# A change to a kernel

A Trainium2 kernel in raw Bass. Each change is traced through the code before it is run; then its result is given, and at the end why.

## The inputs

The reference program's inputs, by name, type and shape:

~~~text
x: float32 [4, 256, 256]
ctx_768: float32 [4, 4096, 192]
mask_BxS2_bf1: bool [4, 4096]
mask_BxS_bf1: bool [4, 256]
L0_xattn_Wq: float32 [256, 256]
L0_xattn_Wk: float32 [192, 256]
L0_xattn_Wv: float32 [192, 256]
L0_xattn_Wo: float32 [256, 256]
L0_attn_Wq: float32 [256, 512]
L0_attn_Wk: float32 [256, 512]
L0_attn_Wv: float32 [256, 512]
L0_attn_Wo: float32 [512, 256]
L0_ffn_gate_W: float32 [8, 256]
L0_ffn_gate_b: float32 [8]
L0_ffn_wi_W: float32 [1024, 256]
L0_ffn_wi_b: float32 [1024]
L0_ffn_wo_W: float32 [256, 1024]
L0_ffn_wo_b: float32 [256]
L0_ffn_lora_A: float32 [8, 4, 256]
L0_ffn_lora_B: float32 [8, 1024, 4]
L1_xattn_Wq: float32 [256, 128]
L1_xattn_Wk: float32 [192, 128]
L1_xattn_Wv: float32 [192, 256]
L1_xattn_W_film_in: float32 [256, 512]
L1_xattn_b_film_in: float32 [512]
L1_xattn_W_film_out: float32 [256, 512]
L1_xattn_b_film_out: float32 [512]
L1_xattn_g_norm_in: float32 [256]
L1_xattn_b_norm_in: float32 [256]
L1_xattn_g_norm_out: float32 [256]
L1_xattn_b_norm_out: float32 [256]
L1_xattn_g_ffn: float32 [256]
L1_xattn_b_ffn: float32 [256]
L1_xattn_W1: float32 [256, 1024]
L1_xattn_b1: float32 [1024]
L1_xattn_W2: float32 [1024, 256]
L1_xattn_b2: float32 [256]
L1_xattn_log_dt: float32 [256]
L1_xattn_A_re: float32 [256, 64]
L1_xattn_A_im: float32 [256, 64]
L1_xattn_C_re: float32 [256, 64]
L1_xattn_C_im: float32 [256, 64]
L1_xattn_D_skip: float32 [256]
L1_xattn_mod_gate: float32 []
L1_attn_Wq: float32 [256, 256]
L1_attn_bq: float32 [256]
L1_attn_Wk: float32 [256, 256]
L1_attn_bk: float32 [256]
L1_attn_Wv: float32 [256, 256]
L1_attn_bv: float32 [256]
L1_attn_Wp: float32 [256, 256]
L1_attn_bp: float32 [256]
L1_ffn_weight: float32 [256, 256]
L1_ffn_bias: float32 [256]
L1_ffn_delta_w: float32 [256, 8]
L1_ffn_delta_act: float32 [1]
~~~

## The kernel

This version passes the check below. Parts that the changes do not touch are left out, as marked.

~~~python
from contextlib import ExitStack, nullcontext
import numpy as np
import concourse.bass as bass
from concourse import mybir
F32 = mybir.dt.float32
BF16 = mybir.dt.bfloat16
I32 = mybir.dt.int32
U8 = mybir.dt.uint8
ALU = mybir.AluOpType
ACT = mybir.ActivationFunctionType
AX = mybir.AxisListType
NB, T, D, NK, CD = 4, 256, 256, 4096, 192
# ... lines 13 to 25 left out
        self.sem, self.step, self.n, self.values, self.counted = sem, step, 0, {}, False
    def up(self, key=None):
        self.n += self.step
        if key is not None:
            assert not self.counted or self.values[key] == self.n, key
            self.values[key] = self.n
        return self.sem, self.step
    def at(self, key):
        return self.sem, self.values[key] if self.counted else 1
    def now(self):
        return self.sem, self.n
    def restart(self):
        self.n, self.counted = 0, True
class Slots:
    def __init__(self, aps):
        self.aps, self.where = aps, {}
        self.restart()
    def restart(self):
        n = len(self.aps)
        self.i, self.until, self.held = -1, [()] * n, [False] * n
    def take(self, key, *until, hold=False):
        n = len(self.aps)
        i = next(k % n for k in range(self.i + 1, self.i + 1 + n) if not self.held[k % n])
        free, self.until[i], self.held[i] = self.until[i], until, hold
        self.i = i
        self.where[key] = i
        return self.aps[i], free
    def release(self, key, *until):
        i = self.where[key]
        self.until[i], self.held[i] = until, False
    def at(self, key):
        return self.aps[self.where[key]]
# ... lines 58 to 66 left out
def woven(lengths, lag=0, depth=2):
    n, r, order = len(lengths), 0, []
    at = [0] * n
    while any(at[k] <= lengths[k] - 1 for k in range(n)):
        for k in range(n):
            ended = at[k] >= lengths[k]
            if ended or r < k * lag or k >= depth and at[k - depth] < lengths[k - depth]:
                continue
            order.append((k, at[k]))
            at[k] += 1
        r += 1
    return order
def mm(e, o, l, r, st, sp):
    return e.matmul(o, l, r, start=st, stop=sp, skip_group_check=True)
def acopy(e, o, i):
    return e.activation(o, i, ACT.Copy)
# ... lines 83 to 85 left out
def build(nc, dr, spec, out):
    ctx = ExitStack()
    with ctx:
        sigs = []
        held = {}
        def sig(name, step=1):
            s = Sig(ctx.enter_context(nc.semaphore(name)), step)
            sigs.append(s)
            return s
# ... lines 95 to 97 left out
        def sbt(c, name, shape, dt=F32):
            names[0] += 1
            return c.enter_context(nc.sbuf_tensor(f"{name}_{names[0]}", shape, dt))
# ... lines 101 to 113 left out
        X = sbt(ctx, "X", [128, 2 * NB, 256])
# ... lines 115 to 118 left out
        R = [ctx.enter_context(nc.psum_tensor(f"R{i}", [128, 1024], F32)) for i in range(3)]
        B2 = [ctx.enter_context(nc.psum_tensor(f"B{i}", [128, 512], F32)) for i in range(2)]
        t_const, cst = pack(ctx, "const")
        ident = cst["ident"]
        LC, LX = dsig("const"), dsig("x")
        FN = {k: sig("stage_end_" + k) for k in ("tensor", "vector", "scalar", "gpsimd")}
        def xrows(b):
            return X[:, 2 * b:2 * b + 2, :]
        def dram_rows(ap):
            return ap.rearrange("(a p) d -> p a d", p=128)
        def tr(e, o, i):
            n = i.shape[0]
            return e.transpose(o, i, ident[0:n, 0:n])
# ... lines 132 to 137 left out
        def norm_stats(e, i, src, S, key):
            for k in range(2):
                e.bn_stats(LNst[:, i, k, :], src[:, k, :]).then_inc(*S.up())
            e.wait_ge(*S.now())
            for k in range(2):
                e.bn_aggr(LNmv[:, i, k, :], LNst[:, i, k, :]).then_inc(*S.up())
            e.wait_ge(*S.now())
            e.tensor_scalar(LNve[:, i, :], LNmv[:, i, :, 1], 1e-5, None, ALU.add).then_inc(*S.up(key))
        def norm_root(e, i):
            return e.tensor_tensor(LNrs[:, i, :], LNve[:, i, :], cst["nhalf"], ALU.pow)
        def norm_apply(e, i, src, dst, S, key):
            for k in range(2):
                ins = e.tensor_scalar(dst[:, k, :], src[:, k, :], LNmv[:, i, k, 0:1], LNrs[:, i, k:k + 1], ALU.subtract, ALU.mult)
            ins.then_inc(*S.up(key))
# ... lines 152 to 157 left out
        def two(ap, a=2):
            return ap.rearrange("p (a t) -> p a t", a=a)
        def row2(v, n=256):
            return v.rearrange("p (o n) -> p o n", o=1).broadcast_to([128, 2, n])
# ... lines 162 to 673 left out
        def stage_hla(c):
# ... lines 675 to 685 left out
            def place(s):
                if s < 6:
                    return ("norm", "xt", "q", "k", "kn", "vn")[s], None
                if s < 26:
                    return "abcde"[(s - 6) % 5], (s - 6) // 5
                return ("f", "out", "add")[s - 26], 3
# ... lines 692 to 796 left out
            def scalar(e):
                for b, s in order:
                    XT, QT, WT, KN, VN, UT, UN, OT = (nb[nm, b % 2] for nm in ("XT", "QT", "WT", "KN", "VN", "UT", "UN", "OT"))
# ... lines 800 to 883 left out
        def stage_moe(c, x1a):
# ... lines 885 to 887 left out
            LG = [sbt(c, f"LG{i}", [128, 2, 40]) for i in range(2)]
            MXX = [sbt(c, f"MXX{i}", [128, 2, 8]) for i in range(2)]
            LM = [sbt(c, f"LM{i}", [128, 2, 32]) for i in range(2)]
# ... lines 891 to 900 left out
            M, V, S, NP, GZ, LW = sig("moe_product"), sig("moe_vector"), sig("moe_inter"), sig("moe_root"), sig("moe_zero"), dsig("w_moe")
# ... lines 902 to 1002 left out
            def scalar(e):
                for kind, *at in plan:
# ... lines 1005 to 1016 left out
                    elif kind == "s4d" and at[0] == "chunk":
                        ch, part = at[1:]
# ... lines 1019 to 1050 left out
            def vector(e):
# ... lines 1052 to 1072 left out
                for kind, *at in plan:
# ... lines 1074 to 1110 left out
                            e.tensor_copy(Z["w1"][0:64, :], Z["dr"][0:64, :]).then_inc(*V4.up())
                            e.tensor_scalar(Z["w1"][64:128, :], Z["di"][64:128, :], -1.0, None, ALU.mult).then_inc(*V4.up())
                            e.tensor_scalar(Z["w2"][0:64, :], Z["di"][0:64, :], -1.0, None, ALU.mult).then_inc(*V4.up())
                            e.tensor_scalar(Z["w2"][64:128, :], Z["dr"][64:128, :], -1.0, None, ALU.mult).then_inc(*V4.up("w2"))
                    elif kind == "s4d" and at[0] == "chunk":
                        ch, part = at[1:]
# ... lines 1117 to 1124 left out
                            e.tensor_tensor(bf["V"], bf["co"], bf["e"], ALU.mult).then_inc(*V4.up(("V", ch)))
# ... lines 1126 to 1141 left out
                    elif kind == "moe":
                        b, s = at
                        i = b % 2
                        xb, lg, mx, lm = xrows(b), LG[i], MXX[i], LM[i]
# ... lines 1146 to 1180 left out
            def gpsimd(e):
# ... lines 1182 to 1184 left out
                for kind, *at in plan:
# ... lines 1186 to 1188 left out
                    elif kind == "s4d" and at[0] == "chunk" and at[2] in (0, 1):
                        ch, part = at[1:]
# ... lines 1191 to 1214 left out
        def stage_x1a(c, x1a):
# ... lines 1216 to 1218 left out
            K1, MRT = OV[:, 0:NK], OV[:, NK:NK + NK // 2].bitcast(BF16)
            SC = [sbt(c, f"SC{i}", [128, 2, NK]) for i in range(2)]
# ... lines 1221 to 1223 left out
            AT = [sbt(c, f"AT{i}", [128, 4, 128]) for i in range(2)]
            QT = [sbt(c, f"QT{i}", [128, 256]) for i in range(2)]
            MV = sbt(c, "MV", [128, 2 * NB, 2])
            RSD = sbt(c, "RSD", [128, 2 * NB])
            XN = sbt(c, "XN", [128, 2, 256])
            XT = two(AT[0][:, :, :].rearrange("p a b -> p (a b)"))
# ... lines 1230 to 1232 left out
            SM = [sbt(c, f"SM{i}", [128, 2, 4]) for i in range(3)]
            ON1, NG1 = sbt(c, "ON1", [128, 1]), sbt(c, "NG1", [128, 1])
            ONB = sbt(c, "ONB", [128, 128], BF16)
            FI = [sbt(c, f"FI{i}", [1, 4], I32) for i in range(2)]
# ... lines 1237 to 1241 left out
            FLAG, NMAX, SUM, REC = range(4)
            NP = 4 * NB
            M, S, V, G = sig("x1_product"), sig("x1_copy"), sig("x1_select"), sig("x1_sum")
# ... lines 1245 to 1248 left out
            def place(p):
                return p // 4, p % 4 // 2, p % 2
# ... lines 1251 to 1264 left out
            def tensor(e):
# ... lines 1266 to 1286 left out
                def scores(p, ch):
                    b, k, hp = place(p)
                    cs = slice(ch * 512, ch * 512 + 512)
                    ps, free = ring.take(("s", p, ch), (S, ("sc", p, ch)))
                    for sg, kk in free:
                        e.wait_ge(*sg.at(kk))
                    if p % 4 == 0:
                        if ch == 0:
                            e.wait_ge(*S.at(("q", b)))
                            e.wait_ge(*MRD.at(b))
                        e.wait_ge(*KC1.at((b, ch)))
                    for n in range(2):
                        r = 32 * (2 * hp + n)
                        mm(e, ps[:, n * 512:n * 512 + 512], ONB[r:r + 1, :], MRT[r:r + 1, cs], True, False)
                    for n in range(2):
                        rows = slice(32 * (2 * hp + n), 32 * (2 * hp + n) + 32)
                        ins = mm(e, ps[:, n * 512:n * 512 + 512], QT[b % 2][rows, 128 * k:128 * k + 128], K1[rows, cs], False, True)
                    ins.then_inc(*M.up(("s", p, ch)))
                def turn(m, g):
                    ps, free = bank.take(("t", m, g), (S, ("t", m, g)))
                    for sg, k in free:
                        e.wait_ge(*sg.at(k))
                    if g == 0:
                        e.wait_ge(*summed(2 * m + 1))
                    for i in range(4):
                        ins = tr(e, ps[:, i * 128:i * 128 + 128], ACC[m % 2][:, (4 * g + i) * 128:(4 * g + i) * 128 + 128])
                    ins.then_inc(*M.up(("t", m, g)))
# ... lines 1314 to 1348 left out
            def scalar(e):
# ... lines 1350 to 1368 left out
                def turned(m, g):
                    if g >= 2 or m > 0:
                        e.wait_ge(*M.at(("c", m, g - 2) if g >= 2 else ("c", m - 1, g + 6)))
                    if (m, g) == (0, 0):
                        e.wait_ge(*M.at(("q", 0)))
                    if g == 4 and query(2 * m + 5) is not None:
                        e.wait_ge(*M.at(("q", query(2 * m + 5))))
                    e.wait_ge(*M.at(("t", m, g)))
                    acopy(e, AT[g % 2][:, :, :], two(bank.at(("t", m, g))[:, :], 4)).then_inc(*S.up(("t", m, g)))
# ... lines 1378 to 1408 left out
            def vector(e):
# ... lines 1410 to 1418 left out
                def mask(b):
# ... lines 1420 to 1435 left out
                    e.tensor_scalar(SM[p % 3][:, h, NMAX:NMAX + 1], t8[:, 0:1], -RS, None, ALU.mult).then_inc(*V.up(("nm", p, h)))
# ... lines 1437 to 1444 left out
                def check(p):
                    sc, t8, fi = SC[p % 2], T8[p % 2], FI[p % 2]
# ... lines 1447 to 1463 left out
                def select(p, h):
                    pm = PM[(2 * p + h) % 3]
                    e.scalar_tensor_tensor(pm[:, :], SC[p % 2][:, h, :], T8[p % 2][:, h, 31:32], pm[:, :], ALU.is_ge, ALU.mult,
                                           accum_out=SM[p % 3][:, h, SUM:SUM + 1]).then_inc(*V.up(("sel", p, h)))
                def add(p, h):
                    sm, acc = SM[p % 3], ACC[place(p)[1]]
                    rc = sm[:, h, REC:REC + 1]
# ... lines 1471 to 1486 left out
                e.tensor_scalar(RSD[:, :], MV[:, :, 1], 1e-5, None, ALU.add).then_inc(*QV.up("ve"))
# ... lines 1488 to 1511 left out
            def gpsimd(e):
# ... lines 1513 to 1515 left out
                for p in range(NP):
                    b, k, hp = place(p)
                    for h in range(2):
# ... lines 1519 to 1521 left out
                        rc = sm[:, h, REC:REC + 1]
# ... lines 1523 to 1572 left out
        def stage_x1b(c, late):
# ... lines 1574 to 1578 left out
            nb = {}
# ... lines 1580 to 1584 left out
            M, V, S, G, LC1 = sig("x1b_product"), sig("x1b_vector"), sig("x1b_copy"), sig("x1b_pool"), dsig("w_x1c")
            order = woven([14] * NB)
# ... lines 1587 to 1698 left out
            def vector(e):
# ... lines 1700 to 1704 left out
                for b, s in order:
                    i = b % 2
                    XN, FI, FO, u, CT2, XF, YF, TA, XQ, HN = (nb[nm, i] for nm in ("XN", "FI", "FO", "u", "CT2", "XF", "YF", "TA", "XQ", "HN"))
                    xb = xrows(b)
# ... lines 1709 to 1717 left out
                    elif s in (2, 3):
                        nm, dst = (("fin", FI), ("fout", FO))[s - 2]
# ... lines 1720 to 1730 left out
                    elif s == 5:
# ... lines 1732 to 1736 left out
                        e.wait_ge(*G.at(("yi", b)))
                        link(YF[:, im, :], YF[:, im, :], XQ, ALU.add, ("yf", b))
                    elif s == 6:
                        e.wait_ge(*M.at(("y", b)))
                        e.wait_ge(*G.at(("sk", b)))
                        e.tensor_tensor(u, two(bank.at(("y", b))[:, :]), CT2, ALU.add).then_inc(*V.up(("y", b)))
                        e.wait_ge(*G.at(("fout", b, 1)))
# ... lines 1744 to 1746 left out
                    elif s == 7:
                        e.wait_ge(*V.at(("xq", b)))
                        norm_stats(e, i, XQ, V, ("ve2", b))
                        e.wait_ge(*G.at(("rs2", b)))
                        norm_apply(e, i, XQ, HN, V, ("hn", b))
                    elif s == 8:
                        e.wait_ge(*V.at(("hn", b)))
                        e.tensor_tensor(HN, HN, row2(w["gf"]), ALU.mult).then_inc(*V.up())
                        link(HN, HN, row2(w["bf"]), ALU.add, ("hb", b))
                    elif s == 12:
                        e.wait_ge(*M.at(("h", b)))
                        e.tensor_tensor(XQ, two(bank.at(("h", b))[:, :]), XQ, ALU.add).then_inc(*V.up(("h", b)))
# ... lines 1759 to 1761 left out
                        e.wait_ge(*G.at(("rs3", b)))
                        norm_apply(e, i, XQ, HN, V, ("ho", b))
                    elif s == 13:
                        e.wait_ge(*V.at(("ho", b)))
                        e.tensor_tensor(HN, HN, row2(w["go"]), ALU.mult).then_inc(*V.up())
                        e.wait_ge(*G.at(("xb", b)))
                        link(xb, xb, HN, ALU.add, ("x", b))
            def gpsimd(e):
                for b, s in order:
                    i = b % 2
                    FI, FO, u, CT2, XF, YF = (nb[nm, i] for nm in ("FI", "FO", "u", "CT2", "XF", "YF"))
                    if s in (0, 1, 7, 12):
                        q = (0, 1, 7, 12).index(s)
                        e.wait_ge(*V.at((f"ve{q}", b)))
                        norm_root(e, i).then_inc(*G.up((f"rs{q}", b)))
                    elif s in (2, 3):
                        nm, dst = (("fin", FI), ("fout", FO))[s - 2]
                        e.wait_ge(*V.at((nm, b)))
                        for h in range(2):
                            part = dst[:, :, 256 * h:256 * h + 256]
                            e.tensor_scalar(part, part, w["mg"], 1.0, ALU.mult, ALU.mult if h else ALU.add).then_inc(*G.up((nm, b, h)))
                    elif s == 5:
                        e.wait_ge(*S.at(("xf", b)))
                        e.tensor_tensor(YF[:, im, :], XF[:, re, :], KF[:, im, :], ALU.mult).then_inc(*G.up(("yi", b)))
                        e.wait_ge(*M.at(("fout", b)))
                        e.tensor_tensor(CT2, u, row2(w["Dsk"]), ALU.mult).then_inc(*G.up(("sk", b)))
                    elif s == 13:
                        e.wait_ge(*V.at(("ho", b)))
                        e.tensor_tensor(xrows(b), xrows(b), row2(w["bo"]), ALU.add).then_inc(*G.up(("xb", b)))
            def sync(e):
                load(e, "x1c", t_x1c, LC1)
                for nm, (t, _) in late.items():
                    load(e, nm, t, LL[nm])
# ... lines 1795 to 1998 stand in the diff
            nb = {}
            for i in range(NB):
                for nm, sh in (("XN", [128, 2, 256]), ("XT", [128, 2, 256]), ("CQ", [128, 2, 256]), ("PW", [128, 2, 256]),
                               ("AM", [128, 2, 8]), ("SCL", [128, 2, 8]), ("RCP", [128, 2, 8]), ("MK", [128, 2, 8])):
                    nb[nm, i] = sbt(c, f"{nm}{i}", sh)
            WT = sbt(c, "WT", [128, 2, 256])
            EDA = sbt(c, "EDA", [128, 1])
            EDW = sbt(c, "EDW", [128, 16])
            M, V, S, NP = sig("q_product"), sig("q_vector"), sig("q_copy"), sig("q_root")
            order = [("w", s) for s in range(1, 5)] + woven([6] * NB, depth=NB)
            def tensor(e):
                for b, s in order:
                    if s == 4:
# ... lines 2012 to 2016 left out
                        transposes(e, ps, nb["CQ", i]).then_inc(*M.up(("xt", b)))
                    elif s == 5:
# ... lines 2019 to 2021 left out
                        e.wait_ge(*S.at(("xt", b)))
# ... lines 2023 to 2026 left out
            def scalar(e):
                e.wait_ge(*LL["qf"].at("qf"))
                for src, dst in (("da", EDA), ("dw", EDW)):
                    e.activation(dst[:, :], w[src], ACT.Tanh, scale=4.0).then_inc(*S.up())
                    e.wait_ge(*S.now())
                    e.activation(dst[:, :], dst[:, :], ACT.Exp, scale=0.5 * LN2).then_inc(*S.up(src))
                for b, s in order:
                    if s == 4:
                        e.wait_ge(*M.at(("xt", b)))
                        dst = WT if b == "w" else nb["XT", b]
                        acopy(e, dst[:, :, :], two(bank.at(("xt", b))[:, :])).then_inc(*S.up(("xt", b)))
            def vector(e):
# ... lines 2039 to 2047 left out
                for b, s in order:
                    i = 0 if b == "w" else b
                    XN, AM, SCL, RCP, MK, CQ, PW = (nb[nm, i] for nm in ("XN", "AM", "SCL", "RCP", "MK", "CQ", "PW"))
# ... lines 2051 to 2056 left out
                    elif s == 1:
                        if b == "w":
                            e.wait_ge(*LL["qf"].at("qf"))
# ... lines 2060 to 2101 left out
                    elif s == 5:
                        xb = xrows(b)
# ... lines 2104 to 2112 left out
                        e.tensor_tensor(xrows(b), xrows(b), row2(w["bias"]), ALU.add).then_inc(*NP.up(("x", b)))
# ... lines 2114 to 2120 left out
        LL = {nm: dsig("w_" + nm) for nm in ("a1", "qf")}
        KM1, KC1, KLD = sig("x1_key_product"), sig("x1_key_copy"), dsig("kernel")
        CT1 = [dsig(f"x1_ct{i}") for i in range(2)]
        OV = sbt(ctx, "OV", [128, 6144])
# ... lines 2125 to 2148 left out
        def vector(e):
            for n, st in enumerate(stages):
                st["vector"](e)
                if n < len(stages) - 1:
                    stage_end(e, "vector", n)
# ... lines 2154 to 2182 left out
def host_layout(I):
    f = np.float32
    z = lambda *s: np.zeros(s, f)
    def rows(wm, parts):
        k, n = wm.shape
        o = z(128, k // parts, n)
        o[:parts] = wm.reshape(k // parts, parts, n).transpose(1, 0, 2)
        return o
    def bcast(v):
        return np.repeat(v.reshape(1, -1), 128, axis=0)
    def padheads(wm):
        k = wm.shape[0]
        o = z(k, 16, 32)
        o[:, :, :16] = wm.reshape(k, 16, 16)
        return o.reshape(k, 512)
    def padrows(wm):
        n = wm.shape[1]
        o = z(16, 32, n)
        o[:, :16] = wm.reshape(16, 16, n)
        return o.reshape(512, n)
# ... lines 2203 to 2205 left out
    DA = np.where(df >= 0, gam ** np.maximum(df, 0), 0.0).astype(f)
    DM = np.where(df >= 1, gam ** np.maximum(df, 0), 0.0).astype(f)
    E17 = z(128, 128)
    for j in range(4):
        E17[32 * j + 16, 32 * j:32 * j + 32] = 1.0
    B16 = np.kron(np.eye(8, dtype=f), np.ones((16, 16), f))
    freq = 2 * np.pi * (g + 0.5) / 512.0
    Fm = np.concatenate([np.cos(np.outer(g, freq)), -np.sin(np.outer(g, freq))], axis=1).astype(f)
    Gm = (np.concatenate([np.cos(np.outer(freq, g)), -np.sin(np.outer(freq, g))], axis=0) * (4.0 / 512.0)).astype(f)
# ... lines 2215 to 2228 stand in the diff
    half = np.concatenate([np.ones((64, 1), f), np.zeros((64, 1), f)])
    packs["s4d"] = dict(ldt=bcast(I["L1_xattn_log_dt"]), Are=dup(I["L1_xattn_A_re"]), Aim=dup(I["L1_xattn_A_im"]),
                        Cre=dup(I["L1_xattn_C_re"]), Cim=dup(I["L1_xattn_C_im"]), q4=half * f(0.25), qpi=half * f(0.5 * np.pi),
                        lv=bcast(np.arange(16, dtype=f)), lu=bcast(16 * np.arange(16, dtype=f)), hpi=np.full((128, 1), 0.5 * np.pi, f))
    packs["x0"] = dict(Wq=rows(I["L0_xattn_Wq"], 128), Wk=rows(I["L0_xattn_Wk"], 96), Wv=rows(I["L0_xattn_Wv"], 96),
                       Wo=rows(padrows(I["L0_xattn_Wo"]), 128), E17=E17, B16=B16)
    packs["hla"] = dict(Wq=rows(I["L0_attn_Wq"], 128), Wk=rows(I["L0_attn_Wk"], 128), Wv=rows(I["L0_attn_Wv"], 128),
                        Wo=rows(I["L0_attn_Wo"], 128), DA=np.concatenate([DA, DA[:, :128]], axis=1),
# ... lines 2237 to 2245 left out
    x1 = {k: I["L1_xattn_" + k] for k in ("Wq", "Wk", "Wv", "W_film_in", "b_film_in", "W_film_out", "b_film_out", "g_norm_in",
                                          "b_norm_in", "g_norm_out", "b_norm_out", "g_ffn", "b_ffn", "W1", "b1", "W2", "b2",
                                          "D_skip", "mod_gate")}
    packs["x1a"] = dict(Wq=rows(x1["Wq"], 128), Wk=rows(x1["Wk"], 96))
    packs["x1b"] = dict(Wv=rows(x1["Wv"], 96), fin=rows(x1["W_film_in"], 128), finb=bcast(x1["b_film_in"]),
                        fout=rows(x1["W_film_out"], 128), foutb=bcast(x1["b_film_out"]), gi=bcast(x1["g_norm_in"]),
                        mg=bcast(x1["mod_gate"].reshape(1)), F=rows(Fm, 128), Gi=rows(Gm, 128))
    packs["x1c"] = dict(bi=bcast(x1["b_norm_in"]), go=bcast(x1["g_norm_out"]), bo=bcast(x1["b_norm_out"]), gf=bcast(x1["g_ffn"]),
# ... lines 2254 to 2266 stand in the diff
    for name, items in packs.items():
        off, views, cols = 0, {}, []
        for k, a in items.items():
            a = np.ascontiguousarray(a, f)
            views[k] = (off, a.shape[1:])
            off += int(np.prod(a.shape[1:]))
            cols.append(a.reshape(128, -1))
        arrays["pk_" + name] = np.ascontiguousarray(np.concatenate(cols, axis=1))
# ... lines 2275 to 2291 left out
~~~

## The check

Each version is built for the chip and then run in the instruction-level simulator with its race detector on. The run must end, and the outputs must be finite and agree with the reference within bounds. A version can fail by a data race, a semaphore race, a deadlock, NaN or inf, wrong values, a read of memory that it has not written, or a refusal by the build. The simulator fills memory that was never written with NaN and refuses most reads of bytes that still belong to an earlier tile.

## Change 1, to the kernel above

~~~diff
--- before.py
+++ after.py
@@ -1795,204 +1795,243 @@
             return dict(tensor=tensor, vector=vector, scalar=scalar, gpsimd=gpsimd, sync=sync, slots=(ring, bank))
         def stage_a1(c, views):
             w = views
-            ring, bank = Slots(R), Slots(B2)
+            SP4 = [R[0][:, 0:512], R[0][:, 512:1024], R[1][:, 0:512], R[1][:, 512:1024]]
+            proj, bank = Slots(R[2:3]), Slots(B2)
             nb = {}
             for i in range(2):
-                for nm, sh in (("XN", [128, 2, 256]), ("XT", [128, 2, 256]), ("Q1", [128, 4, 256]), ("Q2", [128, 4, 256]),
-                               ("KT", [128, 4, 256]), ("VN", [128, 2, 512]), ("PS0", [128, 4, 256]), ("PS1", [128, 4, 256]),
-                               ("PT0", [128, 4, 256]), ("PT1", [128, 4, 256]), ("YT", [128, 4, 256]), ("YS", [128, 256]),
-                               ("RC", [128, 256]), ("MX", [128, 2, 4])):
+                for nm, sh in (("XN", [128, 2, 256]), ("XT", [128, 2, 256]), ("K1", [128, 4, 256]), ("K2", [128, 4, 256]),
+                               ("QT", [128, 4, 256]), ("KT", [128, 4, 256]), ("VN", [128, 2, 272]), ("PS", [128, 4, 384]),
+                               ("PT", [128, 4, 384]), ("YT", [128, 4, 256]), ("MX", [128, 2, 4]), ("SU", [128, 2, 4])):
                     nb[nm, i] = sbt(c, f"{nm}{i}", sh)
-            QMs = [sbt(c, f"QM{i}", [128, 4, 4, 256]) for i in range(2)]
-            M, V, S, NP, GZ = sig("a1_product"), sig("a1_vector"), sig("a1_copy"), sig("a1_root"), sig("a1_zero")
-            order = woven([38] * NB, lag=2)
-            def place(s):
-                if s < 10:
-                    return ("norm", "xt", "q", "qs", "qm", "k", "ks", "kt", "v", "first")[s], 0, 0
-                if s < 34:
-                    return ("mask", "exp", "turn")[s % 3 - 1], (s - 10) // 6, (s - 10) % 6 // 3
-                return ("last", "norm_last", "out", "add")[s - 34], 4, 0
+            IDB, CMB = sbt(c, "IDB", [128, 128], BF16), sbt(c, "CMB", [128, 128], BF16)
+            M, V, S, G = sig("a1_product"), sig("a1_vector"), sig("a1_copy"), sig("a1_pool")
+            NU = 4 * NB
+            parts = (slice(0, 128), slice(128, 384))
+            def pieces(u):
+                if u < 0:
+                    return []
+                b = u // 4 + (2 if u % 4 == 3 else 1)
+                return [(b, p) for p in (("q",), ("k", "v"), ("ks",), ("norm", "xt"))[u % 4]] if b < NB else []
+            begin = [(0, p) for p in ("norm", "xt", "q", "k", "ks", "v")] + [(1, p) for p in ("norm", "xt")]
+            def buf(nm, i):
+                return nb[nm, i % 2]
             def tensor(e):
-                def scores(b, u):
-                    tl, k = u // 2, u % 2
-                    nk = 128 * (k + 1)
-                    ps, free = ring.take(("s", b, u), (V, ("s", b, u)))
-                    for sg, kk in free:
-                        e.wait_ge(*sg.at(kk))
-                    for j in range(4):
-                        ins = mm(e, ps[:, j * 256:j * 256 + nk], QMs[b % 2][:, tl, j, k * 128:k * 128 + 128], nb["KT", b % 2][:, tl, 0:nk], True, True)
-                    ins.then_inc(*M.up(("s", b, u)))
-                def normalise(b, tl):
-                    ps, free = bank.take(("n", b, tl), (V, ("rc", b, tl)))
-                    for sg, kk in free:
-                        e.wait_ge(*sg.at(kk))
-                    e.wait_ge(*S.at(("ys", b, tl)))
-                    mm(e, ps[:, 0:256], w["E17"], nb["YS", b % 2][:, :], True, True).then_inc(*M.up(("n", b, tl)))
-                e.wait_ge(*LL["a1"].at("a1"))
-                for b, s in order:
-                    XN, XT, VN, YT = (nb[nm, b % 2] for nm in ("XN", "XT", "VN", "YT"))
-                    PS, PT = [nb[f"PS{k}", b % 2] for k in range(2)], [nb[f"PT{k}", b % 2] for k in range(2)]
-                    step, tl, k = place(s)
-                    if step == "last" or step == "mask" and k == 0 and tl > 0:
-                        t0 = tl - 1
-                        ps, free = bank.take(("pv", b, t0), (S, ("ys", b, t0)))
-                        for sg, kk in free:
-                            e.wait_ge(*sg.at(kk))
-                        e.wait_ge(*S.at(("pt", b, t0, 1, 1)))
-                        for j in range(4):
-                            cj = slice(128 * t0 + 32 * j, 128 * t0 + 32 * j + 32)
-                            mm(e, ps[32 * j:32 * j + 32, 0:256], VN[:, 0, cj], PT[0][:, j, :], True, False)
-                            ins = mm(e, ps[32 * j:32 * j + 32, 128:256], VN[:, 1, cj], PT[1][:, j, 128:256], False, True)
-                        ins.then_inc(*M.up(("pv", b, t0)))
-                    if step == "xt":
+                def piece(b, p):
+                    XN, XT = buf("XN", b), buf("XT", b)
+                    if p == "xt":
                         ps, free = bank.take(("xt", b), (S, ("xt", b)))
-                        for sg, kk in free:
-                            e.wait_ge(*sg.at(kk))
+                        for sg, k in free:
+                            e.wait_ge(*sg.at(k))
                         e.wait_ge(*V.at(("xn", b)))
                         transposes(e, ps, XN).then_inc(*M.up(("xt", b)))
-                    elif step in ("q", "qs", "k", "ks"):
-                        ps, free = ring.take((step, b), (V, (step, b)))
-                        for sg, kk in free:
-                            e.wait_ge(*sg.at(kk))
-                        if step == "q":
+                    elif p in ("q", "k", "ks"):
+                        ps, free = proj.take((p, b), (V, (p, b)))
+                        for sg, k in free:
+                            e.wait_ge(*sg.at(k))
+                        if p == "q":
                             e.wait_ge(*S.at(("xt", b)))
                         for t4 in range(4):
                             for kc in range(2):
-                                ins = mm(e, ps[:, t4 * 256:t4 * 256 + 256], w["W" + step][:, kc, t4 * 128:t4 * 128 + 128], XT[:, kc, :], kc == 0, kc == 1)
-                        ins.then_inc(*M.up((step, b)))
-                    elif step == "v":
-                        ps, free = ring.take(("v", b), (V, ("v", b)))
-                        for sg, kk in free:
-                            e.wait_ge(*sg.at(kk))
+                                ins = mm(e, ps[:, t4 * 256:t4 * 256 + 256], w["W" + p][:, kc, t4 * 128:t4 * 128 + 128], XT[:, kc, :], kc == 0, kc == 1)
+                        ins.then_inc(*M.up((p, b)))
+                    elif p == "v":
+                        ps, free = bank.take(("v", b), (V, ("v", b)))
+                        for sg, k in free:
+                            e.wait_ge(*sg.at(k))
                         for k2 in range(2):
                             for kc in range(2):
-                                ins = mm(e, ps[:, k2 * 512:k2 * 512 + 512], XT[:, kc, k2 * 128:k2 * 128 + 128], w["Wv"][:, kc, :], kc == 0, kc == 1)
+                                ins = mm(e, ps[:, k2 * 256:k2 * 256 + 256], XT[:, kc, k2 * 128:k2 * 128 + 128], w["Wv"][:, kc, :], kc == 0, kc == 1)
                         ins.then_inc(*M.up(("v", b)))
-                    elif step == "first":
+                def scores(u):
+                    b, tl = u // 4, u % 4
+                    QT, KT = buf("QT", b)[:, tl, :], buf("KT", b)[:, tl, :]
+                    if tl == 0:
+                        e.wait_ge(*V.at(("q", b)))
                         e.wait_ge(*V.at(("kt", b)))
-                        scores(b, 0)
-                    elif step == "exp":
-                        u = tl * 2 + k
-                        if u < 7:
-                            scores(b, u + 1)
-                        if k == 0 and tl > 0:
-                            normalise(b, tl - 1)
-                    elif step == "turn":
-                        for kk in range(k + 1):
-                            ps, free = bank.take(("pt", b, tl, k, kk), (S, ("pt", b, tl, k, kk)))
-                            for sg, k3 in free:
-                                e.wait_ge(*sg.at(k3))
-                            if kk == 0:
-                                e.wait_ge(*S.at(("ex", b, tl, k)))
-                            for j in range(4):
-                                ins = tr(e, ps[:, j * 128:j * 128 + 128], PS[k][:, j, kk * 128:kk * 128 + 128])
-                            ins.then_inc(*M.up(("pt", b, tl, k, kk)))
-                    elif step == "norm_last":
-                        normalise(b, 3)
-                    elif step == "out":
-                        ps, free = bank.take(("out", b), (V, ("out", b)))
-                        for sg, kk in free:
-                            e.wait_ge(*sg.at(kk))
-                        e.wait_ge(*V.at(("y", b, 3)))
-                        for k2 in range(2):
-                            for t4 in range(4):
-                                ins = mm(e, ps[:, k2 * 256:k2 * 256 + 256], YT[:, t4, k2 * 128:k2 * 128 + 128], w["Wp"][:, t4, :], t4 == 0, t4 == 3)
-                        ins.then_inc(*M.up(("out", b)))
+                    if u == 0:
+                        e.wait_ge(*G.at("cm"))
+                    for j in range(4):
+                        rows = slice(32 * j, 32 * j + 32)
+                        if u > 0 and j % 2 == 0:
+                            e.wait_ge(*S.at(("ex", u - 1, j // 2)))
+                        mm(e, SP4[j][:, 0:128], QT[rows, 0:128], KT[rows, 0:128], True, False)
+                    for j in range(4):
+                        rows = slice(32 * j, 32 * j + 32)
+                        mm(e, SP4[j][:, 128:384], QT[rows, 128:256], KT[rows, :], False, False)
+                    for j in range(4):
+                        mm(e, SP4[j][:, 0:128], IDB[:, :], CMB[:, :], False, False)
+                        ins = mm(e, SP4[j][:, 256:384], IDB[:, :], CMB[:, :], False, True)
+                        if j % 2 == 1:
+                            ins.then_inc(*M.up(("s", u, j // 2)))
+                def turn(u):
+                    for n in range(3):
+                        ps, free = bank.take(("pt", u, n), (S, ("pt", u, n)))
+                        for sg, k in free:
+                            e.wait_ge(*sg.at(k))
+                        for j in range(4):
+                            if n < 2 and j == 0:
+                                e.wait_ge(*V.at(("sc", u, n)))
+                            ins = tr(e, ps[:, j * 128:j * 128 + 128], buf("PS", u)[:, j, n * 128:n * 128 + 128])
+                        ins.then_inc(*M.up(("pt", u, n)))
+                def weighted(u):
+                    b, tl = u // 4, u % 4
+                    VN, PT = buf("VN", b), buf("PT", u)
+                    ps, free = bank.take(("pv", u), (S, ("yt", u)))
+                    for sg, k in free:
+                        e.wait_ge(*sg.at(k))
+                    if tl == 0:
+                        e.wait_ge(*V.at(("v", b)))
+                    e.wait_ge(*S.at(("pt", u, 2)))
+                    for j in range(4):
+                        h = 64 * tl + 16 * j
+                        mm(e, ps[32 * j:32 * j + 32, 0:256], VN[:, 0, h:h + 32], PT[:, j, 0:256], True, False)
+                    for j in range(4):
+                        h = 64 * tl + 16 * j
+                        ins = mm(e, ps[32 * j:32 * j + 32, 128:256], VN[:, 1, h:h + 32], PT[:, j, 256:384], False, True)
+                    ins.then_inc(*M.up(("pv", u)))
+                def project(b):
+                    ps, free = bank.take(("out", b), (V, ("out", b)))
+                    for sg, k in free:
+                        e.wait_ge(*sg.at(k))
+                    e.wait_ge(*S.at(("yt", 4 * b + 3)))
+                    for k2 in range(2):
+                        for t4 in range(4):
+                            ins = mm(e, ps[:, k2 * 256:k2 * 256 + 256], buf("YT", b)[:, t4, k2 * 128:k2 * 128 + 128], w["Wp"][:, t4, :], t4 == 0, t4 == 3)
+                    ins.then_inc(*M.up(("out", b)))
+                e.wait_ge(*LL["a1"].at("a1"))
+                for b, p in begin:
+                    piece(b, p)
+                for u in range(NU + 1):
+                    if u < NU:
+                        scores(u)
+                    if u > 0:
+                        turn(u - 1)
+                    for b, p in pieces(u):
+                        piece(b, p)
+                    if u > 0:
+                        weighted(u - 1)
+                    if u >= 5 and u % 4 == 1:
+                        project(u // 4 - 1)
+                project(NB - 1)
             def scalar(e):
-                for b, s in order:
-                    XT, YS = (nb[nm, b % 2] for nm in ("XT", "YS"))
-                    PS, PT = [nb[f"PS{k}", b % 2] for k in range(2)], [nb[f"PT{k}", b % 2] for k in range(2)]
-                    step, tl, k = place(s)
-                    if step == "last" or step == "mask" and k == 0 and tl > 0:
-                        t0 = tl - 1
-                        if t0 > 0:
-                            e.wait_ge(*V.at(("y", b, t0 - 1)))
-                        e.wait_ge(*M.at(("pv", b, t0)))
-                        acopy(e, YS[:, :], bank.at(("pv", b, t0))[:, 0:256]).then_inc(*S.up(("ys", b, t0)))
-                    if step == "xt":
+                def xt(b):
+                    if b >= 2:
+                        e.wait_ge(*M.at(("ks", b - 2)))
+                    e.wait_ge(*M.at(("xt", b)))
+                    acopy(e, buf("XT", b)[:, :, :], two(bank.at(("xt", b))[:, :])).then_inc(*S.up(("xt", b)))
+                def turned(u, n):
+                    if u >= 2 and n == 0:
+                        e.wait_ge(*M.at(("pv", u - 2)))
+                    e.wait_ge(*M.at(("pt", u, n)))
+                    acopy(e, buf("PT", u)[:, :, n * 128:n * 128 + 128], two(bank.at(("pt", u, n))[:, :], 4)).then_inc(*S.up(("pt", u, n)))
+                def exp(u, g):
+                    if u >= 2:
+                        e.wait_ge(*M.at(("pt", u - 2, 2)))
+                        e.wait_ge(*V.at(("sc", u - 2, 1)))
+                    e.wait_ge(*V.at(("mx", u, g)))
+                    for j in (2 * g, 2 * g + 1):
+                        for k in range(2):
+                            ins = e.activation(buf("PS", u)[:, j, parts[k]], SP4[j][:, parts[k]], ACT.Exp, bias=buf("MX", u)[:, k, j:j + 1],
+                                               accum_out=buf("SU", u)[:, k, j:j + 1])
+                    ins.then_inc(*S.up(("ex", u, g)))
+                xt(0)
+                xt(1)
+                for u in range(NU + 1):
+                    if u > 0:
+                        turned(u - 1, 0)
+                        turned(u - 1, 1)
+                    if u < NU:
+                        exp(u, 0)
+                    if u > 0:
+                        turned(u - 1, 2)
+                    if u < NU:
+                        exp(u, 1)
+                    for b, p in pieces(u):
+                        if p == "xt":
+                            xt(b)
+                    if u > 0:
+                        b, tl = (u - 1) // 4, (u - 1) % 4
+                        if tl == 0 and b >= 2:
+                            e.wait_ge(*M.at(("out", b - 2)))
+                        e.wait_ge(*M.at(("pv", u - 1)))
+                        acopy(e, buf("YT", b)[:, tl, :], bank.at(("pv", u - 1))[:, 0:256]).then_inc(*S.up(("yt", u - 1)))
+            def vector(e):
+                def piece(b, p):
+                    xb = xrows(b)
+                    if p == "norm":
+                        norm_stats(e, b % 2, xb, V, ("ve", b))
+                        e.wait_ge(*G.at(("rs", b)))
                         if b >= 2:
-                            e.wait_ge(*V.at(("x", b - 2)))
-                        e.wait_ge(*M.at(("xt", b)))
-                        acopy(e, XT[:, :, :], two(bank.at(("xt", b))[:, :])).then_inc(*S.up(("xt", b)))
-                    elif step == "exp":
-                        nk, u = 128 * (k + 1), tl * 2 + k
-                        e.wait_ge(*V.at(("mx", b, u)))
-                        for j in range(4):
-                            ins = e.activation(PS[k][:, j, 0:nk], PS[k][:, j, 0:nk], ACT.Exp, bias=nb["MX", b % 2][:, k, j:j + 1])
-                        ins.then_inc(*S.up(("ex", b, tl, k)))
-                    elif step == "turn":
-                        for kk in range(k + 1):
-                            e.wait_ge(*M.at(("pt", b, tl, k, kk)))
-                            acopy(e, PT[kk][:, :, k * 128:k * 128 + 128], two(bank.at(("pt", b, tl, k, kk))[:, :], 4)).then_inc(*S.up(("pt", b, tl, k, kk)))
-            def vector(e):
-                def normalise(b, tl):
-                    YS, RC, YT = (nb[nm, b % 2] for nm in ("YS", "RC", "YT"))
-                    e.wait_ge(*M.at(("n", b, tl)))
-                    e.reciprocal(RC[:, :], bank.at(("n", b, tl))[:, 0:256]).then_inc(*V.up(("rc", b, tl)))
-                    e.wait_ge(*V.now())
-                    e.tensor_tensor(YT[:, tl, :], YS[:, :], RC[:, :], ALU.mult).then_inc(*V.up(("y", b, tl)))
+                            e.wait_ge(*M.at(("xt", b - 2)))
+                        norm_apply(e, b % 2, xb, buf("XN", b), V, ("xn", b))
+                    elif p in ("q", "k", "ks"):
+                        dst, rot = buf({"q": "QT", "k": "K1", "ks": "K2"}[p], b), w["rot" + p]
+                        if b >= 2:
+                            if p == "q":
+                                e.wait_ge(*M.at(("s", 4 * (b - 2) + 3, 1)))
+                            else:
+                                e.wait_ge(*V.at(("kt", b - 2)))
+                        e.wait_ge(*M.at((p, b)))
+                        for t4 in range(4):
+                            ins = e.scalar_tensor_tensor(dst[:, t4, :], proj.at((p, b))[:, t4 * 256:t4 * 256 + 256], w["b" + p][:, t4:t4 + 1], rot, ALU.add, ALU.mult)
+                        ins.then_inc(*V.up((p, b)))
+                        if p == "ks":
+                            e.wait_ge(*V.at(("ks", b)))
+                            e.tensor_tensor(buf("KT", b)[:, :, :], buf("K1", b)[:, :, :], buf("K2", b)[:, :, :], ALU.add).then_inc(*V.up(("kt", b)))
+                    elif p == "v":
+                        if b >= 2:
+                            e.wait_ge(*M.at(("pv", 4 * (b - 2) + 3)))
+                        e.wait_ge(*M.at(("v", b)))
+                        e.tensor_tensor(buf("VN", b)[:, :, 0:256], two(bank.at(("v", b))[:, :]), row2(w["bv"]), ALU.add).then_inc(*V.up(("v", b)))
                 e.wait_ge(*LL["a1"].at("a1"))
-                e.wait_ge(*GZ.at("z"))
-                for b, s in order:
-                    XN, Q1, Q2, KT, VN, MX = (nb[nm, b % 2] for nm in ("XN", "Q1", "Q2", "KT", "VN", "MX"))
-                    QM, PS = QMs[b % 2], [nb[f"PS{k}", b % 2] for k in range(2)]
-                    xb = xrows(b)
-                    step, tl, k = place(s)
-                    if step == "norm":
-                        norm_stats(e, b % 2, xb, V, ("ve", b))
-                        e.wait_ge(*NP.at(b))
-                        norm_apply(e, b % 2, xb, XN, V, ("xn", b))
-                    elif step in ("q", "qs", "k", "ks"):
-                        dst, rot = (Q1, Q2)[len(step) - 1], w["rot" + step[0] + "01"[len(step) - 1]]
-                        ps = ring.at((step, b))
-                        if step == "k":
-                            e.wait_ge(*V.at(("qm", b)))
-                        e.wait_ge(*M.at((step, b)))
-                        for t4 in range(4):
-                            ins = e.scalar_tensor_tensor(dst[:, t4, :], ps[:, t4 * 256:t4 * 256 + 256], w["b" + step][:, t4:t4 + 1], rot, ALU.add, ALU.mult)
-                        ins.then_inc(*V.up((step, b)))
-                    elif step == "qm":
-                        e.wait_ge(*V.at(("qs", b)))
-                        for j in range(4):
-                            rows = slice(32 * j, 32 * j + 32)
-                            ins = e.tensor_tensor(QM[rows, :, j, :], Q1[rows, :, :], Q2[rows, :, :], ALU.add)
-                        ins.then_inc(*V.up(("qm", b)))
-                    elif step == "kt":
-                        e.wait_ge(*V.at(("ks", b)))
-                        e.tensor_tensor(KT[:, :, :], Q1[:, :, :], Q2[:, :, :], ALU.add).then_inc(*V.up(("kt", b)))
-                    elif step == "v":
-                        e.wait_ge(*M.at(("v", b)))
-                        e.tensor_tensor(VN[:, :, :], two(ring.at(("v", b))[:, :]), row2(w["bv"], 512), ALU.add).then_inc(*V.up(("v", b)))
-                    elif step == "mask":
-                        nk, u = 128 * (k + 1), tl * 2 + k
-                        so = PS[k][:, :, 0:nk]
-                        cm = w["cm"][:, 128 - 128 * k:128 - 128 * k + nk].rearrange("p (o n) -> p o n", o=1).broadcast_to([128, 4, nk])
-                        if tl > 0:
-                            e.wait_ge(*M.at(("pt", b, tl - 1, k, k)))
-                        e.wait_ge(*M.at(("s", b, u)))
-                        e.tensor_tensor(so, two(ring.at(("s", b, u))[:, :], 4)[:, :, 0:nk], cm, ALU.add).then_inc(*V.up(("s", b, u)))
-                        e.wait_ge(*V.now())
-                        e.tensor_reduce(MX[:, k, :], so, AX.X, ALU.max, negate=True).then_inc(*V.up(("mx", b, u)))
-                    elif step == "exp" and k == 0 and tl > 0:
-                        normalise(b, tl - 1)
-                    elif step == "norm_last":
-                        normalise(b, 3)
-                    elif step == "add":
-                        e.wait_ge(*M.at(("out", b)))
-                        e.tensor_tensor(xb, two(bank.at(("out", b))[:, :]), xb, ALU.add).then_inc(*V.up(("out", b)))
-                        e.wait_ge(*V.now())
-                        e.tensor_tensor(xb, xb, row2(w["bp"]), ALU.add).then_inc(*V.up(("x", b)))
+                for b, p in begin:
+                    piece(b, p)
+                for u in range(NU + 1):
+                    for b, p in pieces(u - 1):
+                        piece(b, p)
+                    if u < NU:
+                        if u >= 2:
+                            e.wait_ge(*S.at(("ex", u - 2, 1)))
+                        for g in range(2):
+                            ps = two(R[g][:, :])
+                            e.wait_ge(*M.at(("s", u, g)))
+                            for k in range(2):
+                                ins = e.tensor_reduce(buf("MX", u)[:, k, 2 * g:2 * g + 2], ps[:, :, parts[k]], AX.X, ALU.max, negate=True)
+                            ins.then_inc(*V.up(("mx", u, g)))
+                        e.wait_ge(*S.at(("ex", u, 1)))
+                        e.reciprocal(buf("SU", u)[:, :, :], buf("SU", u)[:, :, :]).then_inc(*V.up(("rc", u)))
+                        e.wait_ge(*V.at(("rc", u)))
+                        for k in range(2):
+                            part = buf("PS", u)[:, :, parts[k]]
+                            by = buf("SU", u)[:, k, :].rearrange("p (n o) -> p n o", o=1).broadcast_to(list(part.shape))
+                            e.tensor_tensor(part, part, by, ALU.mult).then_inc(*V.up(("sc", u, k)))
+                    if u >= 5 and u % 4 == 1:
+                        added(e, u // 4 - 1)
+                added(e, NB - 1)
+            def added(e, b):
+                xb = xrows(b)
+                e.wait_ge(*M.at(("out", b)))
+                e.tensor_tensor(xb, two(bank.at(("out", b))[:, :]), xb, ALU.add).then_inc(*V.up(("out", b)))
+                e.wait_ge(*V.now())
+                e.tensor_tensor(xb, xb, row2(w["bp"]), ALU.add).then_inc(*V.up(("x", b)))
             def gpsimd(e):
+                def root(b):
+                    e.wait_ge(*V.at(("ve", b)))
+                    norm_root(e, b % 2).then_inc(*G.up(("rs", b)))
                 for i in range(2):
-                    ins = e.memset(QMs[i][:, :, :, :], 0.0)
-                ins.then_inc(*GZ.up("z"))
-                for b, s in order:
-                    if s == 0:
-                        e.wait_ge(*V.at(("ve", b)))
-                        norm_root(e, b % 2).then_inc(*NP.up(b))
+                    e.memset(nb["VN", i][:, :, 256:272], 0.0)
+                e.tensor_copy(IDB[:, :], ident)
+                e.wait_ge(*LL["a1"].at("a1"))
+                e.tensor_copy(CMB[:, :], w["cm"]).then_inc(*G.up("cm"))
+                root(0)
+                root(1)
+                for u in range(NU):
+                    for b, p in pieces(u):
+                        if p == "norm":
+                            root(b)
             def sync(e):
                 pass
-            return dict(tensor=tensor, vector=vector, scalar=scalar, gpsimd=gpsimd, sync=sync, slots=(ring, bank))
+            return dict(tensor=tensor, vector=vector, scalar=scalar, gpsimd=gpsimd, sync=sync, slots=(proj, bank))
         def stage_q(c, views):
             w = views
             ring, bank = Slots(R), Slots(B2)
@@ -2215,14 +2254,10 @@
     inv = (np.float32(1.0) / np.float32(10000.0) ** (np.arange(8, dtype=f) * f(2.0) / f(16.0))).astype(f)
     ang = (np.arange(256, dtype=f)[:, None] * inv[None, :]).astype(f)
     cos, sin = np.cos(ang.astype(np.float64)).T, np.sin(ang.astype(np.float64)).T
-    c32, s32 = z(32, 256), z(32, 256)
-    c32[0:16:2], c32[1:16:2] = cos, cos
-    s32[0:16:2], s32[1:16:2] = -sin, sin
-    rot0, rot1 = np.tile(c32, (4, 1)), np.tile(s32, (4, 1))
+    c16, s16 = np.repeat(cos, 2, axis=0), np.repeat(sin, 2, axis=0)
+    s16[0::2] *= -1.0
     swap = np.arange(256) ^ 1
-    cm = np.where(np.arange(256)[None, :] - 128 <= np.arange(128)[:, None], 0.0, -1e10).astype(f)
-    def hcol(v):
-        return padheads(v.reshape(1, 256)).reshape(4, 128).T
+    cm = np.where(g[None, :128] <= g[:128, None], 0.0, -1e10).astype(f)
     packs = {}
     packs["const"] = dict(ident=np.eye(128, dtype=f), nhalf=np.full((128, 2), -0.5, f))
     dup = lambda a: np.concatenate([a.T, a.T], axis=0)
@@ -2254,13 +2289,18 @@
                         bf=bcast(x1["b_ffn"]), Dsk=bcast(x1["D_skip"]), b2=bcast(x1["b2"]), b1=x1["b1"].reshape(8, 128).T,
                         W1=rows(x1["W1"], 128), W2=rows(x1["W2"], 128))
     a1 = {k: I["L1_attn_" + k] for k in ("Wq", "bq", "Wk", "bk", "Wv", "bv", "Wp", "bp")}
-    bv1 = padheads(a1["bv"].reshape(1, 256))
-    bv1[0, 16::32] = 1.0
-    packs["a1"] = dict(Wq=rows(padheads(a1["Wq"]), 128), Wqs=rows(padheads(a1["Wq"][:, swap]), 128), Wk=rows(padheads(a1["Wk"]), 128),
-                       Wks=rows(padheads(a1["Wk"][:, swap]), 128), Wv=rows(padheads(a1["Wv"]), 128), Wp=rows(padrows(a1["Wp"]), 128),
-                       bq=hcol(a1["bq"]), bqs=hcol(a1["bq"][swap]), bk=hcol(a1["bk"]), bks=hcol(a1["bk"][swap]),
-                       bv=bcast(bv1), E17=E17, bp=bcast(a1["bp"]), rotq0=(rot0 * 0.25).astype(f),
-                       rotq1=(rot1 * 0.25).astype(f), rotk0=rot0, rotk1=rot1, cm=cm)
+    def pairheads(w0, w1):
+        k = w0.shape[0]
+        return np.concatenate([w0.reshape(k, 16, 16), w1.reshape(k, 16, 16)], axis=2).reshape(k, 512)
+    def hcol(v0, v1):
+        return pairheads(v0.reshape(1, 256), v1.reshape(1, 256)).reshape(4, 128).T
+    def rot(t0, t1):
+        return np.tile(np.concatenate([t0, t1]), (4, 1)).astype(f)
+    Wq, Wk, bq, bk = (a1[k] for k in ("Wq", "Wk", "bq", "bk"))
+    packs["a1"] = dict(Wq=rows(pairheads(Wq, Wq[:, swap]), 128), Wk=rows(pairheads(Wk, Wk), 128),
+                       Wks=rows(pairheads(Wk[:, swap], Wk[:, swap]), 128), Wv=rows(a1["Wv"], 128), Wp=rows(padrows(a1["Wp"]), 128),
+                       bq=hcol(bq, bq[swap]), bk=hcol(bk, bk), bks=hcol(bk[swap], bk[swap]), bv=bcast(a1["bv"]),
+                       bp=bcast(a1["bp"]), rotq=rot(0.25 * c16, 0.25 * s16), rotk=rot(c16, c16), rotks=rot(s16, s16), cm=cm)
     packs["qf"] = dict(W=rows(I["L1_ffn_weight"], 128), bias=bcast(I["L1_ffn_bias"]),
                        dw=I["L1_ffn_delta_w"].reshape(2, 128, 8).transpose(1, 0, 2), da=bcast(I["L1_ffn_delta_act"]))
     arrays, spec = {}, {}
~~~

### Trace

1. The diff, in order.
   - `SP4` names four 512-column halves of R[0] and R[1], one 2 KiB bank each. `proj` is one slot (R[2]) and `bank` is two slots (B2).
   - The buffers with two copies become, beside XN and XT, K1, K2, QT, KT, VN (272 wide), PS, PT (384 wide), YT, MX and SU. The bf16 pair IDB and CMB is added. QMs and the GZ semaphore go, and G replaces NP.
   - `pieces(u)` and `begin` give a new schedule over NU = 16 units.
   - `tensor`: `piece`, `scores`, `turn`, `weighted`, `project`, with a loop of 17 trips.
   - `scalar`: `xt`, `turned`, `exp`, and the YT copy.
   - `vector`: `piece`, max, reciprocal, scaling, `added`.
   - `gpsimd`: tail memsets of VN, casts to IDB and CMB, roots.
   - Host: `pairheads`, `hcol`, `rot`, and `cm` cut to 128 columns.

2. PSUM flags in `scores`. For each j, the start matmul covers columns 0:128 of its own bank. It clears the bits of that whole bank over four quadrants. Columns 128:384 follow with start False and find clear bits, so they overwrite. The two mask matmuls then add on 0:128 and 256:384. Columns 128:384 hold queries 128:256 against keys 0:256, so 256:384 is the diagonal block and takes the triangular mask. The four row-group matmuls target four different banks. This agrees with the rules of the Trainium skill's "PSUM — Partial Sum Buffer", and the accumulation holds.

3. Is a score bank overwritten early? `scores(u)` waits for `("ex", u - 1, j // 2)` at j = 0 and 2. That increment sits on the last activation over the two banks of group g. `exp` itself waits on `("mx", u, g)`, placed after both reductions. Both readers are therefore finished before the overwrite.

4. PS, SU and MX each have two copies. `exp(u)` waits for `("pt", u - 2, 2)` and `("sc", u - 2, 1)`, which closes PS and SU. The vector waits for `("ex", u - 2, 1)` before it writes MX. The reciprocal waits for ex(u,1) and scaling waits for `("rc", u)`. Turn n = 0 waits for sc k = 0 (columns 0:128). Turn n = 1 waits for sc k = 1 (128:384), which also covers n = 2. No open access is found here.

5. VN width: the largest h is 64*3 + 48 = 240, and 240 + 32 = 272, the buffer's width. Columns 256:272 come from the gpsimd memset. The tensor waits for G "cm", incremented after those instructions on the same engine. The extra 16 output rows per head meet zero rows of Wp through `padrows`. The last head reads defined zeros.

6. Start of the schedule. `begin` takes `bank` for xt(0) in slot 0, v(0) in slot 1 and xt(1) in slot 0. `proj` goes q(0), k(0), ks(0), each waiting for the vector's drain. The vector walks the same `begin` list in the same order, so each drain is reachable. Scalar runs xt(0) and xt(1). This part does not block.

7. Do trips that lag on the vector block the tensor queue? Vector trip u drains `pieces(u - 1)`, while tensor trip u issues `pieces(u)`.
   - Trip 0: tensor issues q(1). Vector drains it at the start of trip 1.
   - Trip 1: tensor issues k(1), which needs V q(1), reachable at vector trip 1's start. It then issues v(1) and pv(0). There is no project, since u < 5.
   - Trip 2: pt(1,0) takes the slot of v(1). Vector drains k(1) and v(1) at the start of its trip 2, after sc(1), so this passes.
   - Trip 3: xt(2) needs V xn(2), which vector produces at the start of trip 4. Vector trip 3 needs only s(3) and ex(3), issued before xt(2) on tensor and scalar. This passes.
   - Trip 4: q(2) needs `proj` free from ks(1), drained at vector trip 3. This passes.

8. Trip 5 is the first with `project`. By `k % n for k in range(self.i + 1, ...)` with two slots and no `hold`, takes alternate strictly. Tensor trip 5 takes, in order: pt(4,0) in slot A, pt(4,1) in B, pt(4,2) in A. Then `pieces(5)` has 5 % 4 = 1 and b = 5//4 + 1 = 2, giving k(2) on `proj` and v(2) in slot B. Then pv(4) takes A, and project(0) takes out(0) in slot B.

9. What does out(0) wait for? The previous take of slot B was `bank.take(("v", b), (V, ("v", b)))` with b = 2. So project(0) executes a wait on V for ("v", 2) before its matmuls and before incrementing M for ("out", 0).

10. When does the vector drain v(2)? Vector trip 5 drains `pieces(4)` = q(2), performs max, reciprocal and scaling for unit 5, then meets `if u >= 5 and u % 4 == 1: added(e, u // 4 - 1)`. That is added(0), whose wait is `e.wait_ge(*M.at(("out", b)))` with b = 0. v(2) belongs to `pieces(5)`, walked at the start of vector trip 6, later in that queue. The V value of ("v", 2) therefore lies beyond the value of ("out", 0).

11. Could anything break the cycle? Tensor waits for V v(2) before out(0). Vector waits for M out(0) before v(2). Only the vector increments V, and only the tensor queue increments M. Waits on one queue run in program order. Scalar and gpsimd increment neither. Slot parity does not matter, because v, pv and out are three consecutive takes, so out always reuses v's slot. The cycle stands.

12. Are both sides reached? Tensor trip 5: scores(5) needs ex(4), and turn(4) needs sc(4). k(2) needs V q(2), drained at the start of vector trip 5. v(2)'s slot is freed by scalar's turned(4,1). weighted(4) needs V v(1) from vector trip 2. All are available. Vector trip 5 needs s(5) and ex(5,1). Scalar's exp(5,1) follows turned(4,2), which is issued. Both queues arrive at their blocked waits.

13. Remaining places. In the host pack, Wq pairs each head with its swapped columns, rotq carries 0.25 cos and 0.25 sin, and KT doubles the full rotated key. The 32-row product gives the rotated dot product. V now has no ones column, because the sum comes from `accum_out`. SBUF loses two 16 KiB QM buffers, so growth is not a concern.

14. Weighing. The values, flags and buffer reuse examined hold. The cycle between project(0) and added(0) in trip 5 depends only on program order and slot rotation, so it is certain on every schedule. The forecast is that the stage stops there and the run never ends.

Verdict before the run: it deadlocks (chance of passing: 3 in 100).

### Result

The version deadlocked.

~~~text
DeadlockException: Deadlock detected!
simulate(): machine quiescent with 10 timeline(s) still parked — deadlock:
  Core 0: PE waits for DVE, DVE waits for PE.
  The program has branches, so an instruction said to be still to come may never run.
  Core 0: PE is stuck at I-12286 (EventSemaphore, just before kernel.py:80): a1_vector (Sem189) is 59 and must be >= 63. DVE I-19414 (TensorTensor, kernel.py:2014) would add 1, but DVE is stuck at it; 72 more instructions would add to it.
  Core 0: DVE is stuck at I-19414 (TensorTensor, kernel.py:2014): a1_product (Sem188) is 46 and must be >= 47. PE I-12294 (Matmult, kernel.py:80) would add 1, but comes 8 instructions after I-12286, where PE is stuck; 73 more instructions would add to it.
  Core 0: ACT is stuck at I-22904 (Activation, kernel.py:82): a1_product (Sem188) is 46 and must be >= 50. PE I-12294 (Matmult, kernel.py:80) would add 1, but comes 8 instructions after I-12286, where PE is stuck; 73 more instructions would add to it.
  Core 0: PL is stuck at I-24262 (TensorTensor, kernel.py:147): a1_vector (Sem189) is 59 and must be >= 80. DVE I-19414 (TensorTensor, kernel.py:2014) would add 1, but DVE is stu
~~~

## Trying a fix

Steps 9 to 11 found it. PE, at `a1_vector` 59 of 63, wants v(2); DVE, at `a1_product` 46 of 47, wants out(0). `added` must follow the vector's v drain but precede its wait for unit 6's exponentials, which scalar issues behind turned(5,1), and pt(5,1) needs the slot of out(0).

~~~diff
--- before.py
+++ after.py
@@ -1990,4 +1990,6 @@
                     for b, p in pieces(u - 1):
                         piece(b, p)
+                    if u >= 6 and u % 4 == 2:
+                        added(e, u // 4 - 1)
                     if u < NU:
                         if u >= 2:
@@ -2006,6 +2008,4 @@
                             by = buf("SU", u)[:, k, :].rearrange("p (n o) -> p n o", o=1).broadcast_to(list(part.shape))
                             e.tensor_tensor(part, part, by, ALU.mult).then_inc(*V.up(("sc", u, k)))
-                    if u >= 5 and u % 4 == 1:
-                        added(e, u // 4 - 1)
                 added(e, NB - 1)
             def added(e, b):
~~~

Vector trips 6, 10 and 14 now drain k and v before `added`, so v(2) and v(3) free the slots that out(0) and out(1) take. Tensor's pt(5,1) then gets out(0)'s slot before the vector waits for ex(6,1), and no new cycle appears. The last batch keeps its call after the loop. The main risk is a numerical or race fault in later units that the deadlock hid; the printed buffer waits give no sign of one. Chance of passing: 87 in 100.

The patched version passed the check.

The pass confirms that the moved call cures the deadlock and that no later fault shows in the check; the patched version was not run on a chip. Against "trips 6, 10 and 14 now drain k and v before `added`": trip 14 drains neither, since `pieces(13)` is empty. The patch gives up finishing `added(0)` and `added(1)` before the next trip's pieces are drained; `added(2)` keeps its place in the vector's order, because nothing is drained between the old place and the new one. It keeps the rest of the new schedule.

## Why change 1 failed

A wait cannot end if the increments that it needs stand behind a wait in another queue that can end only after it; this comes from the code and the message. Before the change `v` took its slot from `ring` and `out` from `bank`, so no out inherited a release from v. A chip would hang too (not run): the Trainium skill's "Debugging Trainium Hangs" names unsatisfiable semaphore waits as a cause.

The trace in hindsight. The forecast of a deadlock was right, and steps 8 to 10 with the cycle in step 11 decided it.

Step 11 overreaches: "out always reuses v's slot". That holds for out(0) and out(1) only. At u = 13, `pieces(13)` gives b = 4 and is empty, and out(3) also follows no v, so out(2) and out(3) inherit a slot from a pt take. The cycle at out(0) is untouched. Step 6 also says too much of q(0): it is the first take of `proj` and waits for no drain; only k(0) and ks(0) do. In step 7, "needs only s(3) and ex(3)" leaves out ks(1), which vector trip 3 drains first; tensor issues it in trip 2, so the conclusion for that trip stands.

The result bears out steps 7 and 12, and step 6's conclusion: start-up and trips 0 to 4 do not block, and both queues reach their waits. The patched version's pass supports steps 2 to 5 in the simulator.

To carry over. When a rotating slot pool is shared by pieces that one queue fills and others drain, list the takes in order, across trips, and check that each inherited release comes earlier in the draining queue than any wait there on the new product or on work that must follow that take.
